# A change to a kernel

A Trainium2 kernel in raw Bass for eight cores. Each change is traced through the code before it is run; then its result is given, and at the end why.

## The inputs

The reference program's inputs, by name, type and shape, before any split over the cores:

~~~text
x: float32 [4, 128, 64, 160]
L0_conv_w1: float32 [128, 128]
L0_conv_b1: float32 [128]
L0_conv_g1: float32 [128]
L0_conv_be1: float32 [128]
L0_conv_m1: float32 [128]
L0_conv_v1: float32 [128]
L0_conv_off_w: float32 [27, 256, 3, 3]
L0_conv_off_b: float32 [27]
L0_conv_dcn_w: float32 [128, 128, 3, 3]
L0_conv_dcn_b: float32 [128]
L0_conv_g2: float32 [128]
L0_conv_be2: float32 [128]
L0_conv_m2: float32 [128]
L0_conv_v2: float32 [128]
L1_conv_kernel_td: float32 [128, 1, 9, 128]
L1_conv_kernel_dt: float32 [128, 1, 9, 128]
L1_conv_kernel_lr: float32 [128, 1, 9, 128]
L1_conv_kernel_rl: float32 [128, 1, 9, 128]
~~~

## The kernel

This version passes the check below. Parts that the changes do not touch are left out, as marked.

~~~python
from contextlib import ExitStack
import numpy as np
import concourse.bass as bass
from concourse import mybir
F32 = mybir.dt.float32
I32 = mybir.dt.int32
U32 = mybir.dt.uint32
ALU = mybir.AluOpType
ACT = mybir.ActivationFunctionType
B, C, H, W = 4, 128, 64, 160
P = 128
CORES = 8
CORE_OF_IMAGE = (0, 2, 4, 6)
WP = W + 2
PADDED = (H + 2) * WP + 2
TAPS = 9
CORNERS = 4
PATCH = CORNERS * C
TABLE_W = W + 2
TABLE_ROWS = (H + 2) * TABLE_W
TR, TC = 4, 32
BLOCKS, JT = H // TR, W // TC
TILES = BLOCKS * JT
OFFS = 3 * TAPS
KX = 3
STRIDE = 32
SLOTS = 3
GROUP_TAPS = 3
PAIRED_TAPS = 6
BLEND_SLOTS = 3
QUAD = 4
QUADS = TILES // QUAD
INSIDE_SLOTS = 3
FLIPS = 3
FLIP_ROWS = TR + 2
FEAT_ROWS = 16
SP = 4
SW = W + 2 * SP
COL = H + 2 * SP
V_STEPS, H_STEPS = H - 1, W - 1
CUT_FIRST, CUT_STEPS = 100, 11
EPS = 1e-5
STATS = H // 2
N_CONST = 2 * P + JT * 2 * TAPS + OFFS
assert TR * TC == P and C == P and JT * TAPS <= P
def shape_constants():
    c = np.zeros((P, N_CONST), np.float32)
    c[:, 0:P] = np.eye(P, dtype=np.float32)
    c[:, P:2 * P] = np.kron(np.eye(C // 4), np.full((4, 4), 0.25))
    p, tap = np.arange(P), np.arange(TAPS)
    at = np.zeros((P, JT, 2, TAPS), np.float32)
    at[:, :, 0, :] = (p // TC)[:, None, None] + (tap // 3 - 1)
    at[:, :, 1, :] = (p % TC)[:, None, None] + (np.arange(JT) * TC)[None, :, None] + (tap % 3 - 1)
    c[:, 2 * P:N_CONST - OFFS] = at.reshape(P, -1)
    for kx in range(KX):
        c[kx * STRIDE:kx * STRIDE + OFFS, N_CONST - OFFS:] = np.eye(OFFS, dtype=np.float32)
    return c
def feat_units(b):
    return range(0, 3) if b == 0 else range(2 * b + 1, min(2 * b + 3, H // 2))
def first_fill(b):
    return sum(len(feat_units(k)) + 2 for k in range(b))
def build(nc, x, xflip, table, consts, params, w1t, offw, offb, dcnw, sweepw, out):
    with ExitStack() as ctx:
        def sb(name, shape, dt=F32):
            return ctx.enter_context(nc.sbuf_tensor(name, shape, dt))
        def sem(name):
            return ctx.enter_context(nc.semaphore(name))
        cst = sb("cst", [P, N_CONST])
        ident, avg4 = cst[:, 0:P], cst[:, P:2 * P]
# ... lines 70 to 79 left out
        inv1, inv2, c1, c2 = (bn[:, k:k + 1] for k in (2, 3, 4, 5))
# ... lines 81 to 87 left out
        img = sb("img", [P, H, W])
        flip = sb("flip", [P, FLIPS, FLIP_ROWS * WP])
        featx = sb("featx", [P, (FEAT_ROWS + 2) * WP])
# ... lines 91 to 103 left out
        wts = sb("wts", [P, 2, JT, TAPS, CORNERS])
        inside = sb("inside", [P, P])
# ... lines 106 to 110 left out
        corners = big[:, 0:blend_at].rearrange("p (s k c n) -> p s k c n", s=SLOTS, k=TAPS, c=CORNERS)
        blend = big[:, blend_at:samp_at].rearrange("p (s k n) -> p s k n", s=BLEND_SLOTS, k=TAPS)
        samp = big[:, samp_at:samp_at + 2 * samp_size].rearrange("p (q k i n) -> p q k i n", q=2, k=TAPS, i=QUAD)
        dcn_mean = big[:, samp_at:samp_at + JT * P].rearrange("p (j n) -> p j n", j=JT)
        out_cols = big[:, 0:W * H].rearrange("p (w h) -> p w h", h=H)
        sweep_w = big[:, 2 * slot_size:3 * slot_size].rearrange("p (s k o) -> p s k o", s=4, o=C)
        state = big[:, blend_at:blend_at + H * SW].rearrange("p (h w) -> p h w", w=SW)
        assert W * H <= 2 * slot_size + 2 * TAPS * C and TILES % SLOTS == 2 and (TILES - 3) % SLOTS == 2
        pre = sb("pre", [P, QUAD, TR, TC])
        col = sb("col", [P, 2, COL])
        def bank(name):
            return ctx.enter_context(nc.psum_tensor(name, [P, 512], F32))
        turned = [bank(f"turned{u}") for u in range(3)]
        pacc = [bank(f"pacc{u}") for u in range(2)]
        pconv = [bank(f"pconv{u}") for u in range(2)]
        poff = bank("poff")
        psmall, pinside = pacc[1], poff[:, 2 * P:3 * P]
        const_in = sem("const_in")
        w1_in = sem("w1_in")
        offw_in = sem("offw_in")
# ... lines 131 to 147 left out
        mean_kept = sem("mean_kept")
        mean_turned = sem("mean_turned")
        mean_ready = sem("mean_ready")
        flip_ready = sem("flip_ready")
        conv_mm = sem("conv_mm")
        conv_kept = sem("conv_kept")
        off_mm = sem("off_mm")
        calc = sem("calc")
        off_ready = sem("off_ready")
        mask_ready = sem("mask_ready")
        idx_ready = sem("idx_ready")
        wts_ready = sem("wts_ready")
        inside_ready = sem("inside_ready")
        inside_mm = sem("inside_mm")
        inside_kept = sem("inside_kept")
        fetched = [[sem(f"fetched{s}_{u}") for u in range(3)] for s in range(SLOTS)]
        scaled = sem("scaled")
        mixed = sem("mixed")
        blended = sem("blended")
        turn_mm = sem("turn_mm")
        samp_ready = sem("samp_ready")
        acc_mm = sem("acc_mm")
        acc_done = sem("acc_done")
        pre_ready = sem("pre_ready")
        inv2_ready = sem("inv2_ready")
        mid_ready = sem("mid_ready")
        pads_zero = sem("pads_zero")
# ... lines 175 to 181 left out
        out_saved = sem("out_saved")
        def quad_runs(q):
            runs = []
            for i in range(QUAD):
                b, j = tile_at(QUAD * q + i)
                if runs and runs[-1][2] == b:
                    runs[-1][1] = i + 1
                else:
                    runs.append([i, i + 1, b, j])
            return runs
        def tile_at(t):
            return divmod(t, JT)
        def pixels(image, t):
            b, j = tile_at(t)
            return image[:, b * TR:(b + 1) * TR, j * TC:(j + 1) * TC]
        def padded_rows(a, r0, r1):
            return a[:, r0 * WP:r1 * WP].rearrange("p (r w) -> p r w", w=WP)[:, :, 1:1 + W]
        def feat_bank(b, n):
            return turned[n] if b == 0 else pconv[n % 2]
        cuts = [*range(W, 16, -16), 16, 4, 0]
        stores = [(lo, hi) for hi, lo in zip(cuts, cuts[1:])]
        def row_of(sweep, t):
            return t + 1 if sweep == 0 else H - 2 - t
        def row_part(n, part):
            cut = CUT_FIRST - SP * (n % CUT_STEPS)
            return (0, cut) if part == 0 else (cut, W)
        def parts_needed(n, part):
            return 2 * n if part or n % CUT_STEPS == 0 else 2 * n - 1
        def col_of(sweep, t):
            return t + 1 if sweep == 2 else W - 2 - t
# ... lines 212 to 215 left out
        def _(sp):
            for b in range(BLOCKS):
                sp.dma_start(img[:, b * TR:(b + 1) * TR, :], x[:, b * TR:(b + 1) * TR, :]).then_inc(x_in[b], 16)
                if b == 0:
                    sp.dma_start(cst[:], consts).then_inc(const_in, 16)
                    sp.dma_start(prm[:], params).then_inc(const_in, 16)
                    sp.dma_start(offb_sb[:], offb.partition_broadcast(P)).then_inc(const_in, 16)
            sp.dma_start(w1_sb[:], w1t).then_inc(w1_in, 16)
            for b in range(BLOCKS):
                if b >= FLIPS:
                    sp.wait_ge(conv_mm, first_fill(b - FLIPS + 1))
                sp.dma_start(flip[:, b % FLIPS, :], xflip[:, b * TR * WP:(b * TR + FLIP_ROWS) * WP]).then_inc(flip_in[b], 16)
                if b == 0:
                    sp.dma_start(offw_sb[:], offw).then_inc(offw_in, 16)
                if b == 1:
                    sp.dma_start(dcn_sb[:], dcnw).then_inc(dcn_in, 16)
            sp.wait_ge(blended, TILES - SLOTS + 1)
            sp.wait_ge(fetched[(TILES - 1) % SLOTS][2], 16 * GROUP_TAPS * ((TILES - 1) // SLOTS + 1))
            for s in range(4):
                sp.dma_start(sweep_w[:, s], sweepw[:, s]).then_inc(sweep_w_in[s], 16)
            for n, (lo, hi) in enumerate(stores):
                sp.wait_ge(out_ready, W - lo)
                sp.dma_start(out[:, lo:hi, :], out_cols[:, lo:hi, :]).then_inc(out_saved, 16)
            sp.wait_ge(out_saved, 16 * len(stores))
        @block.gpsimd
        def _(pool):
            pool.memset(featx[:], 0.0).then_inc(zeroed, 1)
            for t in range(TILES):
                b, j = tile_at(t)
                s = t % SLOTS
                if j == 0:
                    pool.wait_ge(idx_ready, b + 1)
                if t >= SLOTS:
                    pool.wait_ge(blended, t - SLOTS + 1)
                for k in range(TAPS):
                    pool.indirect_dma_start(
                        out=corners[:, s, k].rearrange("p c n -> p (c n)"), out_offset=None, in_=table,
                        in_offset=bass.IndirectOffsetOnAxis(ap=idx[:, b % 2, j, k:k + 1], axis=0)).then_inc(fetched[s][k // GROUP_TAPS], 16)
            pool.wait_ge(acc_mm, QUADS)
            pool.memset(state[:, :, 0:SP], 0.0).then_inc(pads_zero, 1)
            pool.memset(state[:, :, SP + W:SW], 0.0).then_inc(pads_zero, 1)
            pool.wait_ge(mid_ready, QUADS)
            for n in range(W):
                w = W - 1 - n
                pool.wait_ge(col_ready, H_STEPS + 1 + n)
                pool.tensor_tensor(out_cols[:, w, :], img[:, :, w], col[:, (H_STEPS + n) % 2, SP:SP + H], ALU.add).then_inc(out_ready, 1)
        @block.tensor
        def _(pe):
            def group_average(n):
                for k in range(2):
                    pe.wait_ge(gn_step, 5 * n + 1 + 2 * k)
                    src = mv[:, 0:1] if k == 0 else dev[:, 1:2]
                    pe.matmul(psmall[:, k:k + 1], avg4, src, start=True, stop=True).then_inc(avg_mm, 1)
            def feats(b):
                n = first_fill(b)
                for i, unit in enumerate(feat_units(b)):
                    if b:
                        pe.wait_ge(conv_kept, n + i - 1)
                    pe.matmul(feat_bank(b, n + i)[:, 0:2 * W], w1r[:], img[:, 2 * unit:2 * unit + 2, :].rearrange("p r w -> p (r w)"),
                              start=True, stop=True).then_inc(conv_mm, 1)
            def offset_half(b, i, sources=(0, 1)):
                n = first_fill(b) + len(feat_units(b)) + i
                if 0 in sources:
                    pe.wait_ge(flip_ready, b + 1)
                if 1 in sources:
                    pe.wait_ge(conv_kept, n - i)
                for k in range(6):
                    if k // 3 in sources:
                        at = (2 * i + k % 3) * WP
                        if k < 3:
                            rows = flip[:, b % FLIPS, at:at + 2 * WP]
                        else:
                            at += b * TR % FEAT_ROWS * WP
                            rows = featx[:, at:at + 2 * WP]
                        mm = pe.matmul(pconv[n % 2][0:KX * STRIDE, 0:2 * WP], offw_sb[:, k, :], rows,
                                       start=(k == 0), stop=(k == 5))
                if 1 in sources:
                    mm.then_inc(conv_mm, 1)
            def keep_clock_up(n):
                for _ in range(n):
                    pe.matmul(poff[:, 0:2 * P], ident, cst[:, 0:2 * P], start=True, stop=True)
            def offsets(b):
                pe.wait_ge(conv_kept, first_fill(b + 1))
                if b:
                    pe.wait_ge(inside_kept, b)
                for j in range(JT):
                    mm = pe.matmul(poff[:, j * OFFS:(j + 1) * OFFS], ysb[0:KX * STRIDE, j].rearrange("p r c -> p (r c)"),
                                   sum_kx, start=True, stop=True)
                mm.then_inc(off_mm, 1)
            def turn_inside(b):
                pe.wait_ge(inside_ready, b + 1)
                pe.transpose(pinside, inside[:], ident).then_inc(inside_mm, 1)
            def turn(t):
                pe.wait_ge(blended, t + 1)
                if t:
                    pe.wait_ge(samp_ready, t)
                else:
                    pe.wait_ge(mean_ready, 2)
                for k in range(TAPS):
                    u, i = divmod(k, GROUP_TAPS)
                    mm = pe.transpose(turned[u][:, i * P:(i + 1) * P], blend[:, t % BLEND_SLOTS, k, :], ident)
                mm.then_inc(turn_mm, 1)
            def product(q):
                acc = pacc[q % 2]
                if q >= 2:
                    pe.wait_ge(pre_ready, q - 1)
                for i in range(QUAD):
                    b, j = tile_at(QUAD * q + i)
                    if i == 0 or j == 0:
                        pe.wait_ge(inside_kept, b + 1)
                    pe.matmul(acc[:, i * P:(i + 1) * P], mean_w[:, j, :], inside_t[:, b % INSIDE_SLOTS, :], start=(i == 0), stop=False)
                for i0, i1, b, j in quad_runs(q):
                    row = b * TR % FEAT_ROWS + 1
                    rows = padded_rows(featx, row, row + TR)[:, :, j * TC:(j + i1 - i0) * TC]
                    pe.matmul(acc[:, i0 * P:i1 * P], ident, rows.rearrange("p r (j c) -> p j r c", c=TC), start=False, stop=False)
                pe.wait_ge(samp_ready, QUAD * (q + 1))
                for k in range(TAPS):
                    mm = pe.matmul(acc[:], dcn_sb[:, k, :], samp[:, q % 2, k].rearrange("p i n -> p (i n)"),
                                   start=False, stop=(k == TAPS - 1))
                mm.then_inc(acc_mm, 1)
            pe.wait_ge(const_in, 48)
            pe.wait_ge(x_in[BLOCKS - 8], 16)
            keep_clock_up(10)
            group_average(0)
            pe.wait_ge(norm_ready, 1)
            pe.wait_ge(w1_in, 16)
            pe.matmul(psmall[:, 2:3], w1_sb[:], norm[:, 0, 1:2], start=True, stop=True).then_inc(c1_mm, 1)
            pe.wait_ge(w1_scaled, 1)
            feats(0)
# ... lines 345 to 352 left out
            for k in range(TAPS):
                mm = pe.matmul(psmall[:, 4 + k:5 + k], dcn_sb[:, k, :], norm[:, 0, 1:2], start=True, stop=True)
            mm.then_inc(mean_mm, 1)
            pe.wait_ge(mean_kept, 1 + JT)
            for j in range(JT):
                mm = pe.transpose(turned[j // 4][:, (j % 4) * P:(j % 4 + 1) * P], dcn_mean[:, j, :], ident)
            mm.then_inc(mean_turned, 1)
            turn_inside(0)
            feats(1)
            offset_half(1, 0)
            offset_half(1, 1)
            pe.wait_ge(dcn_scaled, 1)
            for t in range(TILES + 1):
                b, j = tile_at(t)
                if t < TILES:
                    turn(t)
                if b + 1 < BLOCKS:
                    if b and j == 0:
                        offset_half(b + 1, 1)
                    if j == 0:
                        offsets(b + 1)
                    if j == 2:
                        turn_inside(b + 1)
                if b + 2 < BLOCKS:
                    if j == JT - 2:
                        feats(b + 2)
                    if j == JT - 1:
                        offset_half(b + 2, 0)
                if t >= QUAD and t % QUAD == 0:
                    product(t // QUAD - 1)
            keep_clock_up(4)
            group_average(1)
            keep_clock_up(2)
            pe.wait_ge(pads_zero, 2)
            pe.wait_ge(state_norm, 1)
            for sweep in range(2):
                pe.wait_ge(sweep_w_in[sweep], 16)
                for t in range(V_STEPS):
                    n = sweep * V_STEPS + t
                    prev = row_of(sweep, t - 1)
                    for part in range(2):
# ... lines 394 to 396 left out
                        for k in range(TAPS):
                            for half in (slice(0, C // 2), slice(C // 2, C)):
                                mm = pe.matmul(turned[part][half, 0:hi - lo], sweep_w[:, sweep, k, half],
                                               state[:, prev, lo + k:hi + k], start=(k == 0), stop=(k == TAPS - 1))
                        mm.then_inc(row_mm, 1)
            for sweep in range(2, 4):
                pe.wait_ge(sweep_w_in[sweep], 16)
                for t in range(H_STEPS):
                    n = (sweep - 2) * H_STEPS + t
                    pe.wait_ge(col_ready, n + 1)
                    for k in range(TAPS):
                        for half in (slice(0, C // 2), slice(C // 2, C)):
                            mm = pe.matmul(turned[n % 2][half, 0:H], sweep_w[:, sweep, k, half], col[:, n % 2, k:k + H],
                                           start=(k == 0), stop=(k == TAPS - 1))
                    mm.then_inc(col_mm, 1)
                    pe.matmul(pacc[0][0:C // 2, 0:P], ident[:, 0:C // 2], ident, start=True, stop=True)
        @block.scalar
        def _(act):
            def root(n):
                act.wait_ge(gn_step, 5 * n + 4)
                act.activation(dev[:, 3:4], dev[:, 2:3], ACT.Sqrt).then_inc(gn_root, 1)
            def normalize_flip(b):
                rows = padded_rows(flip[:, b % FLIPS], 1 if b == 0 else 0, FLIP_ROWS - (1 if b == BLOCKS - 1 else 0))
                act.wait_ge(flip_in[b], 16)
                act.activation(rows, rows, ACT.Identity, bias=norm[:, 0, 1:2], scale=norm[:, 0, 0:1]).then_inc(flip_ready, 1)
            def keep_feats(b):
                n = first_fill(b)
                for i, unit in enumerate(feat_units(b)):
                    act.wait_ge(conv_mm, n + i + 1)
                    bank = feat_bank(b, n + i)[:, 0:2 * W].rearrange("p (r w) -> p r w", w=W)
                    r = 2 * unit + 1
                    copies = [(r % FEAT_ROWS, 0, 2)]
                    if (r + 1) % FEAT_ROWS == 0 and r + 1 < H:
                        copies.append((0, 1, 2))
                    if r % FEAT_ROWS == 1 and r > 1:
                        copies.append((FEAT_ROWS + 1, 0, 1))
                    for row, k0, k1 in copies:
                        op = act.activation(padded_rows(featx, row, row + k1 - k0), bank[:, k0:k1, :],
                                            ACT.Identity, bias=c1n[:], scale=inv1)
                    op.then_inc(conv_kept, 1)
            def keep_half(b, i):
                n = first_fill(b) + len(feat_units(b)) + i
                if b:
                    act.wait_ge(off_mm, b)
                act.wait_ge(conv_mm, n + 1)
                for kx in range(KX):
                    part = slice(kx * STRIDE, (kx + 1) * STRIDE)
                    rows = pconv[n % 2][part, 0:2 * WP].rearrange("p (r w) -> p r w", w=WP)[:, :, kx:kx + W]
                    op = act.copy(ysb[part, :, 2 * i:2 * i + 2, :].rearrange("p j r c -> p r j c"),
                                  rows.rearrange("p r (j c) -> p r j c", c=TC))
                op.then_inc(conv_kept, 1)
            def masks(b):
                act.wait_ge(off_ready, b + 1)
                if b:
                    act.wait_ge(inside_ready, b)
                act.activation(mask[:], off[:, :, 2 * TAPS:OFFS], ACT.Sigmoid).then_inc(mask_ready, 1)
            def keep_inside(b):
                act.wait_ge(inside_mm, b + 1)
                act.copy(inside_t[:, b % INSIDE_SLOTS, :], pinside).then_inc(inside_kept, 1)
            def scale_corners(t):
                b, j = tile_at(t)
                s = t % SLOTS
                if j == 0:
                    act.wait_ge(wts_ready, b + 1)
                for u in range(3):
                    act.wait_ge(fetched[s][u], 16 * GROUP_TAPS * (t // SLOTS + 1))
                    for k in range(GROUP_TAPS * u, GROUP_TAPS * (u + 1)):
                        for c in range(2 if k < PAIRED_TAPS else 1):
                            op = act.activation(corners[:, s, k, c, :], corners[:, s, k, c, :], ACT.Copy,
                                                scale=wts[:, b % 2, j, k, c:c + 1])
                op.then_inc(scaled, 1)
            def keep_samples(t):
                q, i = divmod(t, QUAD)
                act.wait_ge(turn_mm, t + 1)
                if i == 0 and q >= 2:
                    act.wait_ge(acc_mm, q - 1)
                for u in range(3):
                    op = act.copy(samp[:, q % 2, GROUP_TAPS * u:GROUP_TAPS * (u + 1), i, :],
                                  turned[u][:, 0:GROUP_TAPS * P].rearrange("p (k n) -> p k n", n=P))
                op.then_inc(samp_ready, 1)
            def batch_norm(q):
                act.wait_ge(acc_mm, q + 1)
                if q:
                    act.wait_ge(mid_ready, q)
                act.activation(pre[:].rearrange("p i r w -> p (i r w)"), pacc[q % 2][:], ACT.Relu, bias=c2).then_inc(pre_ready, 1)
            act.wait_ge(bn_step, 1)
            act.activation(bn[:, 6:8], bn[:, 0:2], ACT.Sqrt).then_inc(bn_root, 1)
            root(0)
# ... lines 485 to 493 left out
            for u in range(2):
                n = min(4, JT - 4 * u)
                act.copy(mean_w[:, 4 * u:4 * u + n, :].rearrange("p j o -> p (j o)"), turned[u][:, 0:n * P]).then_inc(mean_ready, 1)
            keep_inside(0)
            normalize_flip(1)
            keep_feats(1)
            keep_half(1, 0)
            keep_half(1, 1)
            for t in range(TILES + 4):
                b, j = tile_at(t)
                if t < TILES:
                    scale_corners(t)
                if 1 <= t <= TILES:
                    keep_samples(t - 1)
                if b and b + 1 < BLOCKS:
                    if j == 0:
                        keep_feats(b + 1)
                    if j == 1:
                        keep_half(b + 1, 0)
                        keep_half(b + 1, 1)
                if b + 1 < BLOCKS:
                    if j == 2:
                        masks(b + 1)
                    if j == JT - 1:
                        keep_inside(b + 1)
                if t >= 7 and t % QUAD == 3:
                    batch_norm(t // QUAD - 1)
                if b + 2 < BLOCKS and j == JT - 2:
                    normalize_flip(b + 2)
            root(1)
            act.wait_ge(norm_ready, 2)
            for r0, r1 in norm_rows:
                act.activation(state[:, r0:r1, SP:SP + W], img[:, r0:r1, :], ACT.Identity,
                               bias=norm[:, 1, 1:2], scale=norm[:, 1, 0:1]).then_inc(state_norm, 1)
            for t in range(H_STEPS):
                act.wait_ge(col_ready, t + 2)
                act.copy(state[:, :, SP + col_of(2, t)], col[:, (t + 1) % 2, SP:SP + H]).then_inc(col_kept, 1)
        @block.vector
        def _(dve):
            def group_norm(n):
                s0 = 5 * n
                dve.wait_ge(stats_done, BLOCKS * (n + 1))
                dve.bn_aggr(mv[:], stat[:].rearrange("p n s -> p (n s)")).then_inc(gn_step, 1)
                dve.wait_ge(gn_step, s0 + 1)
                dve.wait_ge(avg_mm, 2 * n + 1)
                dve.tensor_tensor(dev[:, 0:1], mv[:, 0:1], psmall[:, 0:1], ALU.subtract).then_inc(gn_step, 1)
                dve.wait_ge(gn_step, s0 + 2)
                dve.scalar_tensor_tensor(out=dev[:, 1:2], in0=dev[:, 0:1], scalar=dev[:, 0:1], in1=mv[:, 1:2],
                                         op0=ALU.mult, op1=ALU.add).then_inc(gn_step, 1)
                dve.wait_ge(avg_mm, 2 * n + 2)
                dve.tensor_scalar(dev[:, 2:3], psmall[:, 1:2], EPS, None, ALU.add).then_inc(gn_step, 1)
                dve.wait_ge(gn_root, n + 1)
                dve.reciprocal(norm[:, n, 0:1], dev[:, 3:4]).then_inc(gn_step, 1)
                dve.wait_ge(gn_step, s0 + 5)
                dve.scalar_tensor_tensor(out=norm[:, n, 1:2], in0=psmall[:, 0:1], scalar=-1.0, in1=norm[:, n, 0:1],
                                         op0=ALU.mult, op1=ALU.mult).then_inc(norm_ready, 1)
            links = [0]
            def link(op):
                links[0] += 1
                op.then_inc(calc, 1)
                dve.wait_ge(calc, links[0])
            ys, xs = slice(0, TAPS), slice(TAPS, 2 * TAPS)
            def row_numbers(b):
                y0 = float(b * TR)
                dve.wait_ge(off_mm, b + 1)
                link(dve.tensor_tensor(off[:], poff[:, 0:JT * OFFS].rearrange("p (j n) -> p j n", j=JT), base[:], ALU.add))
                dve.tensor_scalar(off[:, :, ys], off[:, :, ys], -1.0 - y0, H - y0, ALU.max, ALU.min)
                dve.tensor_scalar(off[:, :, xs], off[:, :, xs], -1.0, float(W), ALU.max, ALU.min).then_inc(off_ready, 1)
            def row_floors(b):
                dve.wait_ge(off_ready, b + 1)
                at = off[:, :, 0:2 * TAPS]
                link(dve.tensor_copy(fl_i[:], at))
                link(dve.tensor_copy(fl[:], fl_i[:]))
                link(dve.tensor_tensor(gt[:], fl[:], at, ALU.is_gt))
                link(dve.tensor_tensor(fl[:], fl[:], gt[:], ALU.subtract))
                dve.tensor_tensor(frac[:], at, fl[:], ALU.subtract)
                link(dve.scalar_tensor_tensor(out=row_no[:], in0=fl[:, :, ys], scalar=float(TABLE_W), in1=fl[:, :, xs],
                                              op0=ALU.mult, op1=ALU.add))
                dve.tensor_scalar(idx[:, b % 2], row_no[:], float((b * TR + 1) * TABLE_W + 1), None, ALU.add).then_inc(idx_ready, 1)
            def patch_weights(b):
                dve.wait_ge(mask_ready, b + 1)
                w = wts[:, b % 2]
                fy, fx = frac[:, :, ys], frac[:, :, xs]
                link(dve.tensor_tensor(wa[:], fx, mask[:], ALU.mult))
                link(dve.tensor_tensor(wb[:], mask[:], wa[:], ALU.subtract))
                dve.tensor_tensor(w[:, :, :, 3], fy, wa[:], ALU.mult)
                link(dve.tensor_tensor(w[:, :, :, 1], fy, wb[:], ALU.mult))
                dve.tensor_tensor(w[:, :, :, 2], wa[:], w[:, :, :, 3], ALU.subtract)
                dve.tensor_tensor(w[:, :, :, 0], wb[:], w[:, :, :, 1], ALU.subtract).then_inc(wts_ready, 1)
            def inside_weights(b):
                y0 = float(b * TR)
                if b:
                    dve.wait_ge(inside_mm, b)
                dve.tensor_scalar(low[:, :, ys], off[:, :, ys], -1.0, H - y0, ALU.mult, ALU.add)
                link(dve.tensor_scalar(low[:, :, xs], off[:, :, xs], -1.0, float(W), ALU.mult, ALU.add))
                dve.scalar_tensor_tensor(out=gt[:, :, ys], in0=off[:, :, ys], scalar=1.0 + y0, in1=low[:, :, ys], op0=ALU.add, op1=ALU.min)
                link(dve.scalar_tensor_tensor(out=gt[:, :, xs], in0=off[:, :, xs], scalar=1.0, in1=low[:, :, xs], op0=ALU.add, op1=ALU.min))
                link(dve.scalar_tensor_tensor(out=low[:, :, ys], in0=gt[:, :, ys], scalar=1.0, in1=mask[:], op0=ALU.min, op1=ALU.mult))
                dve.scalar_tensor_tensor(out=inside[:, 0:JT * TAPS].rearrange("p (j k) -> p j k", j=JT), in0=gt[:, :, xs], scalar=1.0,
                                         in1=low[:, :, ys], op0=ALU.min, op1=ALU.mult).then_inc(inside_ready, 1)
            def add_corner(t, c):
                b, j = tile_at(t)
                slot = corners[:, t % SLOTS]
                if c == 1:
                    dve.wait_ge(scaled, t + 1)
                    dve.tensor_tensor(slot[:, 0:PAIRED_TAPS, 0, :], slot[:, 0:PAIRED_TAPS, 0, :], slot[:, 0:PAIRED_TAPS, 1, :], ALU.add)
                else:
                    dve.wait_ge(mixed, 2 * t + c - 1)
                if c == CORNERS - 1 and t >= BLEND_SLOTS:
                    dve.wait_ge(turn_mm, t - BLEND_SLOTS + 1)
                for k in range(PAIRED_TAPS if c == 1 else 0, TAPS):
                    op = dve.scalar_tensor_tensor(out=blend[:, t % BLEND_SLOTS, k] if c == CORNERS - 1 else slot[:, k, 0, :],
                                                  in0=slot[:, k, c, :], scalar=wts[:, b % 2, j, k, c:c + 1], in1=slot[:, k, 0, :],
                                                  op0=ALU.mult, op1=ALU.add)
                op.then_inc(blended if c == CORNERS - 1 else mixed, 1)
            def finish_quad(q):
                dve.wait_ge(pre_ready, q + 1)
                for i0, i1, b, j in quad_runs(q):
                    here = img[:, b * TR:(b + 1) * TR, j * TC:(j + i1 - i0) * TC].rearrange("p r (j c) -> p j r c", c=TC)
                    op = dve.tensor_tensor(here, here, pre[:, i0:i1], ALU.add)
                op.then_inc(mid_ready, 1)
            def block_stats(b):
                for i in range(2):
                    n = 2 * b + i
                    op = dve.bn_stats(stat[:, n, :], img[:, 2 * n:2 * n + 2, :].rearrange("p r w -> p (r w)"))
                op.then_inc(stats_done, 1)
            dve.memset(ones[:], 1.0)
            dve.memset(inside[:], 0.0)
            dve.memset(dcn_mean[:], 0.0)
            dve.memset(col[:], 0.0).then_inc(zeroed, 1)
            dve.wait_ge(const_in, 48)
            pr = prm[:].rearrange("p (l v) -> p l v", v=5)
            dve.tensor_scalar(bn[:, 0:2], pr[:, :, 4], EPS, None, ALU.add).then_inc(bn_step, 1)
            dve.wait_ge(bn_root, 1)
            dve.reciprocal(bn[:, 0:2], bn[:, 6:8]).then_inc(bn_step, 1)
# ... lines 629 to 632 left out
            for l in range(2):
                dve.scalar_tensor_tensor(out=bn[:, 4 + l:5 + l], in0=bn[:, 6 + l:7 + l], scalar=bn[:, 2 + l:3 + l],
                                         in1=pr[:, l, 2:3], op0=ALU.mult, op1=ALU.add).then_inc(bn_step, 1)
            dve.tensor_copy(base[:], offb_sb[:].unsqueeze(1).to_broadcast([P, JT, OFFS])).then_inc(bn_step, 1)
            dve.wait_ge(bn_step, 6)
            dve.tensor_tensor(base[:, :, 0:2 * TAPS], base[:, :, 0:2 * TAPS], pixel_yx, ALU.add).then_inc(bn_step, 1)
            dve.wait_ge(bn_step, 7)
            dve.tensor_scalar(inv2_diag[:], ident, inv2, None, ALU.mult).then_inc(inv2_ready, 1)
            for b in range(BLOCKS):
                dve.wait_ge(x_in[b], 16)
# ... lines 643 to 645 left out
            dve.wait_ge(w1_in, 16)
            dve.tensor_scalar(w1r[:], w1_sb[:], norm[:, 0, 0:1], None, ALU.mult).then_inc(w1_scaled, 1)
            dve.wait_ge(c1_mm, 1)
            dve.scalar_tensor_tensor(out=c1n[:], in0=psmall[:, 2:3], scalar=inv1, in1=c1, op0=ALU.mult, op1=ALU.add).then_inc(c1_ready, 1)
            row_numbers(0)
            row_floors(0)
# ... lines 652 to 654 left out
            dve.scalar_tensor_tensor(out=dcn_sb[:], in0=dcn_sb[:], scalar=norm[:, 0, 0:1],
                                     in1=psmall[:, P:2 * P].unsqueeze(1).to_broadcast([P, TAPS, C]),
                                     op0=ALU.mult, op1=ALU.mult).then_inc(dcn_scaled, 1)
            dve.tensor_scalar(mean_w[:, 0, 0:TAPS], psmall[:, 4:4 + TAPS], inv2, None, ALU.mult).then_inc(mean_kept, 1)
            dve.wait_ge(mean_kept, 1)
            for j in range(JT):
                dve.tensor_copy(dcn_mean[:, j, j * TAPS:(j + 1) * TAPS], mean_w[:, 0, 0:TAPS]).then_inc(mean_kept, 1)
            for t in range(TILES + 5):
                b, j = tile_at(t)
                if t < TILES:
                    add_corner(t, 1)
                if t >= 2 * QUAD and t % QUAD == 0:
                    finish_quad(t // QUAD - 2)
                if b + 1 < BLOCKS:
                    if j == 1:
                        row_numbers(b + 1)
                    if j == 2:
                        patch_weights(b + 1)
                if t < TILES:
                    add_corner(t, 2)
                if b + 1 < BLOCKS:
                    if j == 1:
                        row_floors(b + 1)
                    if j == 2:
                        inside_weights(b + 1)
                if t < TILES:
                    add_corner(t, 3)
                if 2 <= b < BLOCKS and j == 3:
                    dve.wait_ge(mid_ready, (JT * (b - 1) - 1) // QUAD + 1)
                    block_stats(b - 2)
                if b == BLOCKS - 4 and j == 3:
                    dve.memset(featx[:, (FEAT_ROWS + 1) * WP:(FEAT_ROWS + 2) * WP], 0.0)
            dve.wait_ge(mid_ready, QUADS)
            block_stats(BLOCKS - 2)
            block_stats(BLOCKS - 1)
            group_norm(1)
            for sweep in range(2):
                for t in range(V_STEPS):
                    n = sweep * V_STEPS + t
                    if sweep == 0 and row_of(sweep, t) in norm_waits:
                        dve.wait_ge(state_norm, norm_waits[row_of(sweep, t)])
                    for part in range(2):
# ... lines 697 to 699 left out
                        dve.scalar_tensor_tensor(out=row, in0=turned[part][:, 0:hi - lo], scalar=0.0, in1=row,
                                                 op0=ALU.max, op1=ALU.add).then_inc(row_ready, 1)
            dve.wait_ge(row_ready, 4 * V_STEPS)
            dve.tensor_copy(col[:, 0, SP:SP + H], state[:, :, SP]).then_inc(col_ready, 1)
# ... lines 704 to 716 left out
def patches(image):
    full = np.zeros((H + 3, W + 3, C), np.float32)
    full[1:1 + H, 1:1 + W] = image.transpose(1, 2, 0)
    rows = [full[dy:dy + H + 2, dx:dx + W + 2] for dx in range(2) for dy in range(2)]
    return np.concatenate(rows, -1).reshape(TABLE_ROWS, PATCH)
def kernel(x, L0_conv_w1, L0_conv_b1, L0_conv_g1, L0_conv_be1, L0_conv_m1, L0_conv_v1, L0_conv_off_w, L0_conv_off_b,
# ... lines 723 to 753 left out
    def given(name):
        a = used[0][f"in_{name}"]
        return nc.dram_tensor(f"in_{name}", a.shape, mybir.dt.from_np(a.dtype), kind="ExternalInput").ap()
    args = [given(n) for n in ("x", "xflip", "table", "consts", "params", "w1t", "offw", "offb", "dcnw", "sweepw")]
    out = nc.dram_tensor("out_0", (C, W, H), F32, kind="ExternalOutput").ap()
# ... lines 759 to 762 left out
~~~

## The check

Each version is built for the chip and then run in the instruction-level simulator with its race detector on. The run must end, and the outputs must be finite and agree with the reference within bounds. A version can fail by a data race, a semaphore race, a deadlock, NaN or inf, wrong values, a read of memory that it has not written, or a refusal by the build. The simulator fills memory that was never written with NaN and refuses most reads of bytes that still belong to an earlier tile.

## Change 1, to the kernel above

~~~diff
--- before.py
+++ after.py
@@ -26,14 +26,17 @@
 STRIDE = 32
 SLOTS = 3
 GROUP_TAPS = 3
-PAIRED_TAPS = 6
-BLEND_SLOTS = 3
+ACT_CORNERS = 2
+BLEND_SLOTS = 2
 QUAD = 4
+FREE_AT = 2 * WP + 8
 QUADS = TILES // QUAD
 INSIDE_SLOTS = 3
 FLIPS = 3
 FLIP_ROWS = TR + 2
-FEAT_ROWS = 16
+FEAT_ROWS = 20
+ZERO_ROW = (H // 4 - 1) * 4 % FEAT_ROWS + 5
+BIAS_ROW = 5 * 9
 SP = 4
 SW = W + 2 * SP
 COL = H + 2 * SP
@@ -42,6 +45,7 @@
 EPS = 1e-5
 STATS = H // 2
 N_CONST = 2 * P + JT * 2 * TAPS + OFFS
+assert ZERO_ROW == (H + 1) % FEAT_ROWS and BIAS_ROW == JT * TAPS
 assert TR * TC == P and C == P and JT * TAPS <= P
 def shape_constants():
     c = np.zeros((P, N_CONST), np.float32)
@@ -116,15 +120,13 @@
         sweep_w = big[:, 2 * slot_size:3 * slot_size].rearrange("p (s k o) -> p s k o", s=4, o=C)
         state = big[:, blend_at:blend_at + H * SW].rearrange("p (h w) -> p h w", w=SW)
         assert W * H <= 2 * slot_size + 2 * TAPS * C and TILES % SLOTS == 2 and (TILES - 3) % SLOTS == 2
-        pre = sb("pre", [P, QUAD, TR, TC])
         col = sb("col", [P, 2, COL])
         def bank(name):
             return ctx.enter_context(nc.psum_tensor(name, [P, 512], F32))
-        turned = [bank(f"turned{u}") for u in range(3)]
-        pacc = [bank(f"pacc{u}") for u in range(2)]
+        turned = [bank(f"turned{u}") for u in range(5)]
+        pacc = bank("pacc")
         pconv = [bank(f"pconv{u}") for u in range(2)]
-        poff = bank("poff")
-        psmall, pinside = pacc[1], poff[:, 2 * P:3 * P]
+        psmall, poff, pinside = turned[4], pconv[0][:, FREE_AT:FREE_AT + JT * OFFS], pconv[1][:, FREE_AT:FREE_AT + P]
         const_in = sem("const_in")
         w1_in = sem("w1_in")
         offw_in = sem("offw_in")
@@ -167,8 +169,6 @@
         turn_mm = sem("turn_mm")
         samp_ready = sem("samp_ready")
         acc_mm = sem("acc_mm")
-        acc_done = sem("acc_done")
-        pre_ready = sem("pre_ready")
         inv2_ready = sem("inv2_ready")
         mid_ready = sem("mid_ready")
         pads_zero = sem("pads_zero")
@@ -198,6 +198,15 @@
             return a[:, r0 * WP:r1 * WP].rearrange("p (r w) -> p r w", w=WP)[:, :, 1:1 + W]
         def feat_bank(b, n):
             return turned[n] if b == 0 else pconv[n % 2]
+        def turned_runs(t):
+            runs = []
+            for k in range(TAPS):
+                u, i = divmod(t % 2 * TAPS + k, 4)
+                if runs and runs[-1][2] == u:
+                    runs[-1][1] = k + 1
+                else:
+                    runs.append([k, k + 1, u, i])
+            return runs
         cuts = [*range(W, 16, -16), 16, 4, 0]
         stores = [(lo, hi) for hi, lo in zip(cuts, cuts[1:])]
         def row_of(sweep, t):
@@ -271,6 +280,10 @@
                 for i, unit in enumerate(feat_units(b)):
                     if b:
                         pe.wait_ge(conv_kept, n + i - 1)
+                        if (n + i) % 2:
+                            pe.wait_ge(inside_kept, b - 1)
+                        else:
+                            pe.wait_ge(off_ready, b)
                     pe.matmul(feat_bank(b, n + i)[:, 0:2 * W], w1r[:], img[:, 2 * unit:2 * unit + 2, :].rearrange("p r w -> p (r w)"),
                               start=True, stop=True).then_inc(conv_mm, 1)
             def offset_half(b, i, sources=(0, 1)):
@@ -293,32 +306,31 @@
                     mm.then_inc(conv_mm, 1)
             def keep_clock_up(n):
                 for _ in range(n):
-                    pe.matmul(poff[:, 0:2 * P], ident, cst[:, 0:2 * P], start=True, stop=True)
+                    pe.matmul(turned[3][:, 0:2 * P], ident, cst[:, 0:2 * P], start=True, stop=True)
             def offsets(b):
                 pe.wait_ge(conv_kept, first_fill(b + 1))
-                if b:
-                    pe.wait_ge(inside_kept, b)
                 for j in range(JT):
                     mm = pe.matmul(poff[:, j * OFFS:(j + 1) * OFFS], ysb[0:KX * STRIDE, j].rearrange("p r c -> p (r c)"),
                                    sum_kx, start=True, stop=True)
                 mm.then_inc(off_mm, 1)
             def turn_inside(b):
+                pe.wait_ge(conv_kept, first_fill(min(b + 2, BLOCKS)))
                 pe.wait_ge(inside_ready, b + 1)
                 pe.transpose(pinside, inside[:], ident).then_inc(inside_mm, 1)
             def turn(t):
                 pe.wait_ge(blended, t + 1)
-                if t:
-                    pe.wait_ge(samp_ready, t)
+                if t >= 2:
+                    pe.wait_ge(samp_ready, t - 1)
                 else:
                     pe.wait_ge(mean_ready, 2)
-                for k in range(TAPS):
-                    u, i = divmod(k, GROUP_TAPS)
-                    mm = pe.transpose(turned[u][:, i * P:(i + 1) * P], blend[:, t % BLEND_SLOTS, k, :], ident)
+                for k0, k1, u, i in turned_runs(t):
+                    for k in range(k0, k1):
+                        mm = pe.transpose(turned[u][:, (i + k - k0) * P:(i + k - k0 + 1) * P], blend[:, t % BLEND_SLOTS, k, :], ident)
                 mm.then_inc(turn_mm, 1)
             def product(q):
-                acc = pacc[q % 2]
-                if q >= 2:
-                    pe.wait_ge(pre_ready, q - 1)
+                acc = pacc
+                if q:
+                    pe.wait_ge(mid_ready, q)
                 for i in range(QUAD):
                     b, j = tile_at(QUAD * q + i)
                     if i == 0 or j == 0:
@@ -353,33 +365,30 @@
             for k in range(TAPS):
                 mm = pe.matmul(psmall[:, 4 + k:5 + k], dcn_sb[:, k, :], norm[:, 0, 1:2], start=True, stop=True)
             mm.then_inc(mean_mm, 1)
-            pe.wait_ge(mean_kept, 1 + JT)
+            pe.wait_ge(mean_kept, 2 + JT)
             for j in range(JT):
                 mm = pe.transpose(turned[j // 4][:, (j % 4) * P:(j % 4 + 1) * P], dcn_mean[:, j, :], ident)
             mm.then_inc(mean_turned, 1)
-            turn_inside(0)
             feats(1)
             offset_half(1, 0)
             offset_half(1, 1)
             pe.wait_ge(dcn_scaled, 1)
-            for t in range(TILES + 1):
+            for t in range(TILES + 2):
                 b, j = tile_at(t)
                 if t < TILES:
                     turn(t)
-                if b + 1 < BLOCKS:
-                    if b and j == 0:
-                        offset_half(b + 1, 1)
-                    if j == 0:
+                if t > QUAD and t % QUAD == 1:
+                    product((t - 1) // QUAD - 1)
+                if b < BLOCKS and j == 0:
+                    if b + 1 < BLOCKS:
                         offsets(b + 1)
-                    if j == 2:
-                        turn_inside(b + 1)
+                    turn_inside(b)
                 if b + 2 < BLOCKS:
-                    if j == JT - 2:
+                    if j == 1:
                         feats(b + 2)
-                    if j == JT - 1:
+                    if j == 3:
                         offset_half(b + 2, 0)
-                if t >= QUAD and t % QUAD == 0:
-                    product(t // QUAD - 1)
+                        offset_half(b + 2, 1)
             keep_clock_up(4)
             group_average(1)
             keep_clock_up(2)
@@ -409,7 +418,7 @@
                             mm = pe.matmul(turned[n % 2][half, 0:H], sweep_w[:, sweep, k, half], col[:, n % 2, k:k + H],
                                            start=(k == 0), stop=(k == TAPS - 1))
                     mm.then_inc(col_mm, 1)
-                    pe.matmul(pacc[0][0:C // 2, 0:P], ident[:, 0:C // 2], ident, start=True, stop=True)
+                    pe.matmul(pacc[0:C // 2, 0:P], ident[:, 0:C // 2], ident, start=True, stop=True)
         @block.scalar
         def _(act):
             def root(n):
@@ -461,24 +470,18 @@
                 for u in range(3):
                     act.wait_ge(fetched[s][u], 16 * GROUP_TAPS * (t // SLOTS + 1))
                     for k in range(GROUP_TAPS * u, GROUP_TAPS * (u + 1)):
-                        for c in range(2 if k < PAIRED_TAPS else 1):
-                            op = act.activation(corners[:, s, k, c, :], corners[:, s, k, c, :], ACT.Copy,
-                                                scale=wts[:, b % 2, j, k, c:c + 1])
+                        for c in range(ACT_CORNERS):
+                            op = act.activation(corners[:, s, k, c, :], corners[:, s, k, c, :], ACT.Copy, scale=wts[:, b % 2, j, k, c:c + 1])
                 op.then_inc(scaled, 1)
             def keep_samples(t):
                 q, i = divmod(t, QUAD)
                 act.wait_ge(turn_mm, t + 1)
                 if i == 0 and q >= 2:
                     act.wait_ge(acc_mm, q - 1)
-                for u in range(3):
-                    op = act.copy(samp[:, q % 2, GROUP_TAPS * u:GROUP_TAPS * (u + 1), i, :],
-                                  turned[u][:, 0:GROUP_TAPS * P].rearrange("p (k n) -> p k n", n=P))
+                for k0, k1, u, at in turned_runs(t):
+                    op = act.copy(samp[:, q % 2, k0:k1, i, :],
+                                  turned[u][:, at * P:(at + k1 - k0) * P].rearrange("p (k n) -> p k n", n=P))
                 op.then_inc(samp_ready, 1)
-            def batch_norm(q):
-                act.wait_ge(acc_mm, q + 1)
-                if q:
-                    act.wait_ge(mid_ready, q)
-                act.activation(pre[:].rearrange("p i r w -> p (i r w)"), pacc[q % 2][:], ACT.Relu, bias=c2).then_inc(pre_ready, 1)
             act.wait_ge(bn_step, 1)
             act.activation(bn[:, 6:8], bn[:, 0:2], ACT.Sqrt).then_inc(bn_root, 1)
             root(0)
@@ -494,32 +497,28 @@
             for u in range(2):
                 n = min(4, JT - 4 * u)
                 act.copy(mean_w[:, 4 * u:4 * u + n, :].rearrange("p j o -> p (j o)"), turned[u][:, 0:n * P]).then_inc(mean_ready, 1)
-            keep_inside(0)
             normalize_flip(1)
             keep_feats(1)
             keep_half(1, 0)
             keep_half(1, 1)
-            for t in range(TILES + 4):
+            for t in range(TILES + 2):
                 b, j = tile_at(t)
                 if t < TILES:
                     scale_corners(t)
-                if 1 <= t <= TILES:
-                    keep_samples(t - 1)
-                if b and b + 1 < BLOCKS:
-                    if j == 0:
-                        keep_feats(b + 1)
-                    if j == 1:
-                        keep_half(b + 1, 0)
-                        keep_half(b + 1, 1)
-                if b + 1 < BLOCKS:
+                if b + 1 < BLOCKS and j == 3:
+                    masks(b + 1)
+                if t >= 2:
+                    keep_samples(t - 2)
+                if b and j == 0 and b + 1 < BLOCKS:
+                    keep_half(b + 1, 0)
+                    keep_half(b + 1, 1)
+                if b < BLOCKS and j == 2:
+                    keep_inside(b)
+                if b + 2 < BLOCKS:
                     if j == 2:
-                        masks(b + 1)
-                    if j == JT - 1:
-                        keep_inside(b + 1)
-                if t >= 7 and t % QUAD == 3:
-                    batch_norm(t // QUAD - 1)
-                if b + 2 < BLOCKS and j == JT - 2:
-                    normalize_flip(b + 2)
+                        normalize_flip(b + 2)
+                    if j == 3:
+                        keep_feats(b + 2)
             root(1)
             act.wait_ge(norm_ready, 2)
             for r0, r1 in norm_rows:
@@ -591,26 +590,30 @@
                 link(dve.scalar_tensor_tensor(out=low[:, :, ys], in0=gt[:, :, ys], scalar=1.0, in1=mask[:], op0=ALU.min, op1=ALU.mult))
                 dve.scalar_tensor_tensor(out=inside[:, 0:JT * TAPS].rearrange("p (j k) -> p j k", j=JT), in0=gt[:, :, xs], scalar=1.0,
                                          in1=low[:, :, ys], op0=ALU.min, op1=ALU.mult).then_inc(inside_ready, 1)
-            def add_corner(t, c):
+            def weigh(t):
                 b, j = tile_at(t)
-                slot = corners[:, t % SLOTS]
-                if c == 1:
-                    dve.wait_ge(scaled, t + 1)
-                    dve.tensor_tensor(slot[:, 0:PAIRED_TAPS, 0, :], slot[:, 0:PAIRED_TAPS, 0, :], slot[:, 0:PAIRED_TAPS, 1, :], ALU.add)
-                else:
-                    dve.wait_ge(mixed, 2 * t + c - 1)
-                if c == CORNERS - 1 and t >= BLEND_SLOTS:
+                s = t % SLOTS
+                if j == 0:
+                    dve.wait_ge(wts_ready, b + 1)
+                for u in range(3):
+                    dve.wait_ge(fetched[s][u], 16 * GROUP_TAPS * (t // SLOTS + 1))
+                    for k in range(GROUP_TAPS * u, GROUP_TAPS * (u + 1)):
+                        for c in range(ACT_CORNERS, CORNERS):
+                            op = dve.tensor_scalar(corners[:, s, k, c, :], corners[:, s, k, c, :], wts[:, b % 2, j, k, c:c + 1], None, ALU.mult)
+                op.then_inc(mixed, 1)
+            def add_corners(t):
+                dve.wait_ge(scaled, t + 1)
+                dve.wait_ge(mixed, t + 1)
+                if t >= BLEND_SLOTS:
                     dve.wait_ge(turn_mm, t - BLEND_SLOTS + 1)
-                for k in range(PAIRED_TAPS if c == 1 else 0, TAPS):
-                    op = dve.scalar_tensor_tensor(out=blend[:, t % BLEND_SLOTS, k] if c == CORNERS - 1 else slot[:, k, 0, :],
-                                                  in0=slot[:, k, c, :], scalar=wts[:, b % 2, j, k, c:c + 1], in1=slot[:, k, 0, :],
-                                                  op0=ALU.mult, op1=ALU.add)
-                op.then_inc(blended if c == CORNERS - 1 else mixed, 1)
+                dve.tensor_reduce(blend[:, t % BLEND_SLOTS], corners[:, t % SLOTS].rearrange("p k c n -> p k n c"),
+                                  mybir.AxisListType.X, ALU.add).then_inc(blended, 1)
             def finish_quad(q):
-                dve.wait_ge(pre_ready, q + 1)
-                for i0, i1, b, j in quad_runs(q):
-                    here = img[:, b * TR:(b + 1) * TR, j * TC:(j + i1 - i0) * TC].rearrange("p r (j c) -> p j r c", c=TC)
-                    op = dve.tensor_tensor(here, here, pre[:, i0:i1], ALU.add)
+                dve.wait_ge(acc_mm, q + 1)
+                for i in range(QUAD):
+                    here = pixels(img, QUAD * q + i)
+                    acc = pacc[:, i * P:(i + 1) * P].rearrange("p (r c) -> p r c", c=TC)
+                    op = dve.scalar_tensor_tensor(out=here, in0=acc, scalar=0.0, in1=here, op0=ALU.max, op1=ALU.add)
                 op.then_inc(mid_ready, 1)
             def block_stats(b):
                 for i in range(2):
@@ -618,7 +621,8 @@
                     op = dve.bn_stats(stat[:, n, :], img[:, 2 * n:2 * n + 2, :].rearrange("p r w -> p (r w)"))
                 op.then_inc(stats_done, 1)
             dve.memset(ones[:], 1.0)
-            dve.memset(inside[:], 0.0)
+            dve.memset(inside[:, BIAS_ROW:BIAS_ROW + 1], 1.0)
+            dve.memset(inside[:, BIAS_ROW + 1:], 0.0)
             dve.memset(dcn_mean[:], 0.0)
             dve.memset(col[:], 0.0).then_inc(zeroed, 1)
             dve.wait_ge(const_in, 48)
@@ -659,31 +663,27 @@
             dve.wait_ge(mean_kept, 1)
             for j in range(JT):
                 dve.tensor_copy(dcn_mean[:, j, j * TAPS:(j + 1) * TAPS], mean_w[:, 0, 0:TAPS]).then_inc(mean_kept, 1)
+            dve.tensor_copy(dcn_mean[:, :, BIAS_ROW:BIAS_ROW + 1], c2.unsqueeze(1).to_broadcast([P, JT, 1])).then_inc(mean_kept, 1)
             for t in range(TILES + 5):
                 b, j = tile_at(t)
                 if t < TILES:
-                    add_corner(t, 1)
+                    weigh(t)
                 if t >= 2 * QUAD and t % QUAD == 0:
                     finish_quad(t // QUAD - 2)
                 if b + 1 < BLOCKS:
-                    if j == 1:
+                    if j == 2:
                         row_numbers(b + 1)
-                    if j == 2:
-                        patch_weights(b + 1)
+                        row_floors(b + 1)
+                if b == BLOCKS - 3 and j == JT - 1:
+                    dve.memset(featx[:, ZERO_ROW * WP:(ZERO_ROW + 1) * WP], 0.0)
                 if t < TILES:
-                    add_corner(t, 2)
-                if b + 1 < BLOCKS:
-                    if j == 1:
-                        row_floors(b + 1)
-                    if j == 2:
-                        inside_weights(b + 1)
-                if t < TILES:
-                    add_corner(t, 3)
+                    add_corners(t)
+                if b + 1 < BLOCKS and j == 3:
+                    patch_weights(b + 1)
+                    inside_weights(b + 1)
                 if 2 <= b < BLOCKS and j == 3:
                     dve.wait_ge(mid_ready, (JT * (b - 1) - 1) // QUAD + 1)
                     block_stats(b - 2)
-                if b == BLOCKS - 4 and j == 3:
-                    dve.memset(featx[:, (FEAT_ROWS + 1) * WP:(FEAT_ROWS + 2) * WP], 0.0)
             dve.wait_ge(mid_ready, QUADS)
             block_stats(BLOCKS - 2)
             block_stats(BLOCKS - 1)
~~~

### Trace

1. Diff in order.
   - Constants: `BLEND_SLOTS` 2, `FEAT_ROWS` 20, `ZERO_ROW` 5, `BIAS_ROW` 45, `FREE_AT` 332.
   - PSUM: five `turned` banks, one `pacc`, two `pconv`. `psmall` becomes `turned[4]`; `poff` and `pinside` move to the tails of `pconv[0]` and `pconv[1]`.
   - `pre`, `pre_ready`, `acc_done` and `batch_norm` go.
   - `turned_runs(t)` packs 18 transposes of two tiles into five banks.
   - Tensor engine: new waits in `feats`, `turn_inside`, `turn` and `product`; both `offset_half` calls at j=3, `feats` at j=1, `turn_inside(b)` at j=0.
   - Scalar engine: two corners per tap; `keep_samples(t - 2)`; `keep_feats` at j=3, `keep_half` at j=0, `keep_inside` at j=2.
   - Vector engine: `weigh`, `add_corners` by `tensor_reduce`, `finish_quad` from `pacc`, the bias row through `inside` and `dcn_mean`, and a moved memset of the `featx` zero row.

2. Sizes. BLOCKS is 16, JT 5, TILES 80. The banks number 5+1+2 = 8. `poff` ends at 332+135 = 467 and `pinside` at 460, both under 512. `slot_size` is 9·512 = 4608, so `out_cols` needs 10240 against 9216+2304 = 11520. `state` begins at 13824 with two blend slots and ends at 24576; the two `samp` halves end at 13824+2304+9216 = 25344. These fit. `featx` grows by 648 floats while `pre` frees 512 and a blend slot frees 1152.

3. Does the bias still arrive? `inside[:, 45]` is 1 and later columns are 0; `inside_weights` writes columns 0 to 44 only. `dcn_mean[:, :, 45]` receives `c2`, and the tensor engine's wait of `2 + JT` = 7 matches 1+5+1 increments. After the transposes row 45 contributes `c2` times 1. `finish_quad` then applies max with 0 and adds `img`, with one PSUM operand, which is legal for the vector engine. This reproduces the old Relu.

4. Corners. `weigh` scales corners 2 and 3 after `fetched`; the scalar engine scales 0 and 1. `add_corners` waits `scaled` and `mixed` at t+1, and for `turn_mm` t-1 before reusing blend slot t%2. The gather into a slot waits `blended`. These are closed.

5. `pconv` sharing. Fills for b≥1 are 4b+1 (bank 1), 4b+2 (bank 0), then halves 4b+3 and 4b+4. `feats` waits `inside_kept` for odd fills and `off_ready` for even ones, so neither tail is being read as its bank is written. In block 15 fills are 61, 62, 63, so half 62 goes into bank 0 with no even feat before it. Is `poff` of block 14 still being read? `row_numbers(14)` runs at vector t=67, before `add_corners(68)`, and `turn(68)` waits `blended` 69. Its first operation is also waited on through `link`. Closed.

6. Deadlock. The tensor engine at t=5k+1 waits `off_ready` k+2, from vector t=5k+2. Could the vector engine need the tensor engine first? A `finish_quad(q)` there runs at t=4q+8, and its product ran at tensor t=4q+5, already passed. `add_corners(5k+1)` needs `turn(5k-1)`, also passed. `product(q)` at t=4q+5 waits `mid_ready` q, from vector t=4q+4. The last product is q=19 at t=81, inside `range(TILES + 2)`; its finish is at vector t=84, inside the loop. No cycle shows.

7. Bank use of `turned`. `turned_runs` for even t gives banks 0, 1 and column group 0 of bank 2. For odd t it gives groups 1 to 3 of bank 2, then bank 3, then two groups of bank 4. So bank 2 is shared by neighbouring tiles. `turn(t)` does `pe.wait_ge(samp_ready, t - 1)`, which shows only that tile t-2 was copied. For t=3, tile 2 may still be under copy: the scalar engine's `keep_samples(2)` reads `turned[2][:, 0:128]`, while `turn(3)` writes `turned[2][:, 128:512]`.

   The other wait, `blended` 4, comes from the vector engine and does not follow `keep_samples(2)`, which the scalar engine issues after `scale_corners(4)`. The columns differ, but the Trainium skill's PSUM page states that two engines on one bank and quadrant collide whichever addresses they touch. This is unordered from the first pairs of tiles onward, for example `turn(1)` against `keep_samples(0)`.

8. The zero row. `offset_half(15, 1)` is now issued at tensor t=68, since b=13 and j=3. Its base is 60 % 20 = 0. With i=1 and k=5, `at` is (2+2) rows, so it reads `featx` rows 4 and 5. Row 5 stands for padded row 65, the bottom zero row.

   Its memset is `if b == BLOCKS - 3 and j == JT - 1`, vector t=69, after `weigh(69)`. What orders the read after it? The tensor waits are `flip_ready` 16 and `conv_kept` 62, both from the scalar engine, plus `blended` 69 from `add_corners(68)`, which precedes the memset on the vector queue. None follows the memset, and the memset increments nothing. On the other side, the vector engine by t=69 has waited `turn_mm` 67 and `acc_mm` 16, neither of which covers `offset_half(15, 1)`.

   So the read and the write are unordered. Before the memset, row 5 holds padded row 45 of the features, so the read can also give wrong offsets. The earlier version had the memset at t=63 and this half at t=70, behind later `blended` waits; moving the half to t=68 and the memset to t=69 lost that order.

9. Other `featx` reuse. `keep_feats(b+2)` writes padded rows 4b+11 to 4b+14 over ring rows 4b-9 to 4b-6. The last product using block b-2 is issued by t=5b-1, before `feats(b+2)` at 5b+1, and `keep_feats` waits that fill's `conv_mm`. Closed. Ring aliases 20 and 21 stay within 22 rows.

10. `psmall` in `turned[4]`: `turn(1)` waits `blended` 2, after the vector prologue that reads `psmall`. At the end, `product(19)` waits `samp_ready` 80 before `keep_clock_up(4)` writes `turned[3]`. Closed, as far as the printed prologue shows (partly left out: kernel).

11. Two unordered pairs stand. The bank-2 overlap is met first but needs bank-level checking or coinciding timing. The row-5 read against the memset is a same-byte race on every schedule's ordering graph. Wrong values could follow from it, but a race detector should report the race. The forecast is a data race.

Verdict before the run: it fails with a data race (chance of passing: 4 in 100).

### Result

The version failed with a data race.

~~~text
PsumBankConflict: PSUM bank conflict (core 0): PE WRITE(turned2) and the earlier Activation READ(turned2) both use PSUM bank 2, partitions 0-31, and nothing orders them: the earlier instruction is Activation instruction #81 and engine PE is only synchronized with Activation instructions through #60.
Prior Instruction I-15762 : ACT TensorCopy out=[dt.float32@big_set+20224:[[25344, 128], [1, 128]]] in=[dt.float32@turned2_set:[[512, 128], [1, 128]]]  update:S[samp_ready]++1
Current Instruction I-2823 :  PE Matmult wait:S[mean_ready]>=2 out=[dt.float32@turned2_set+128:[[512, 128], [1, 128]]] in=[dt.float32@cst_set:[[373, 128], [1, 128]], dt.float32@big_set+14976:[[25344, 128], [1, 128]]] start_tensor_calc=True stop_tensor_calc=True is_transpose=True tile_size=(128, 128) tile_position=(0, 0) 
~~~

## Trying a fix

Step 7 found this fault. `turn(1)` writes `turned[2]` from column 128, synchronized with Activation only through #60; instruction #81 is `keep_samples(0)` reading that bank. Bank 2 needs `samp_ready` t. Step 8's unordered memset is mended too: t=65 follows `finish_quad(14)` and precedes `blended` 69.

~~~diff
--- before.py
+++ after.py
@@ -324,5 +324,7 @@
                 else:
                     pe.wait_ge(mean_ready, 2)
-                for k0, k1, u, i in turned_runs(t):
+                for k0, k1, u, i in sorted(turned_runs(t), key=lambda run: run[2] == 2):
+                    if t and u == 2:
+                        pe.wait_ge(samp_ready, t)
                     for k in range(k0, k1):
                         mm = pe.transpose(turned[u][:, (i + k - k0) * P:(i + k - k0 + 1) * P], blend[:, t % BLEND_SLOTS, k, :], ident)
@@ -675,5 +677,5 @@
                         row_numbers(b + 1)
                         row_floors(b + 1)
-                if b == BLOCKS - 3 and j == JT - 1:
+                if b == BLOCKS - 3 and j == 0:
                     dve.memset(featx[:, ZERO_ROW * WP:(ZERO_ROW + 1) * WP], 0.0)
                 if t < TILES:
~~~

Every write to the shared bank now follows the previous tile's copy, while the other banks keep the older wait and are filled first. The new wait could deadlock, but `keep_samples(t - 1)` needs `scale_corners(t + 1)` and `blended` t-1, never `turn(t)`. The memset follows `acc_mm` 15, the last read of old row 5, and precedes the half at t=68. A fault in left-out prologue lines remains the main risk. Chance of passing: 84 in 100.

The patched version passed the check.

The run confirms that the patched version passes, though not on a chip. The patch cures the bank-2 fault and keeps five banks. It gives up some overlap: `turn(t)` holds its bank-2 taps until tile t-1 is copied. For even t that is slightly more than needed, since `samp_ready` also covers banks 3 and 4. No run tested the memset hunk alone, so the row-5 race rests on the printed order.

## Why change 1 failed

The deciding rule is the Trainium skill's, on its PSUM page: two engines that access one bank and quadrant at the same time collide even at disjoint columns. In the first kernel each `turn(t)` with t ≥ 1 waited `samp_ready` t, so every earlier copy was done.

For the row-5 memset the rule is plain order between engines on the same bytes. The first kernel's later `blended` waits gave it for its zero row, which was ring row 17.

A chip is exposed to the bank overlap too: if the accesses coincide, the page gives status 1004 and wrong reads.

The trace in hindsight. Step 7 decided it, naming bank 2 and the exact pair. The figures it and step 8 rest on were recounted and hold: 18 taps over five banks, `samp_ready` t-1, `turn_mm` 67, `conv_kept` 62 and `acc_mm` 16. The result settles that the checker reports the bank conflict from missing order.

Step 8's second fault, the memset at t=69 against `offset_half(15, 1)` at t=68, was not reached by the message. Step 10 rested partly on the left-out prologue.

To carry over. When packing shifts tiles across PSUM banks and relaxes a wait by one tile, list which tiles share each bank and check that the wait covers every copy out of that bank in the quadrants being written, whatever its columns.
